# Placement of the second-exponential step relative to the next block's score products in the hand-ordered prologue of the cross-attention block

A Trainium2 kernel in Tile, reviewed for correctness before it was run.

## The reference

~~~python
import numpy as np
import jax
import jax.numpy as jnp
def _softmax(x, axis=-1):
    return jax.nn.softmax(x, axis=axis)
def _gelu(x):
    return jax.nn.gelu(x, approximate=True)
def _silu(x):
    return jax.nn.silu(x)
def _sigmoid(x):
    return jax.nn.sigmoid(x)
def _layernorm(x, axis=-1, eps=1e-05):
    m = jnp.mean(x, axis=axis, keepdims=True)
    v = jnp.var(x, axis=axis, keepdims=True)
    return (x - m) / jnp.sqrt(v + eps)
def _scatter_add(tgt, idx, src, axis=0):
    return tgt.at[idx].add(src)
def _segment_sum(src, seg, n):
    return jax.ops.segment_sum(src, seg, n)
kernel_name = 'mk_pixart_seq_d1_seqx_r2_67aa4b'
def setup_inputs(seed: int=0):
    np.random.seed(seed)
    _w = jnp.asarray
    def _rec_inputs():
        import jax
        import jax.numpy as jnp
        _rk = jax.random.key(seed)
        x = -0.0003929 + 0.9999 * jax.random.normal(jax.random.fold_in(_rk, 1), (16, 1024, 512), jnp.float32)
        _lenS = 1024 - jax.random.randint(jax.random.fold_in(_rk, 7), (16,), 0, max(1, 1024 // 4) + 1, jnp.int32)
        _lenS2 = 64 - jax.random.randint(jax.random.fold_in(_rk, 8), (16,), 0, max(1, 64 // 4) + 1, jnp.int32)
        _ctx_1024P = jax.random.normal(jax.random.fold_in(_rk, 11), (16, 16, 512), jnp.float32)
        _ctx_1024c = jax.random.dirichlet(jax.random.fold_in(_rk, 511), 0.3 * jnp.ones((16,), jnp.float32), (16, 64))
        _ctx_1024t = jnp.einsum('bsk,bkd->bsd', _ctx_1024c, _ctx_1024P)
        _ctx_1024t = _ctx_1024t * jax.lax.rsqrt(jnp.mean(jnp.square(_ctx_1024t)) + 1e-12) * 0.953939
        ctx_1024 = -1.39393e-06 + 0.999914 * (_ctx_1024t + 0.3 * jax.random.normal(jax.random.fold_in(_rk, 611), (16, 64, 512), jnp.float32))
        cond_1024 = -0.00920427 + 1.00102 * jax.random.normal(jax.random.fold_in(_rk, 12), (16, 512), jnp.float32)
        return (x, ctx_1024, cond_1024)
    x, ctx_1024, cond_1024 = _rec_inputs()
    def _L0_xcond_setup():
        import jax, jax.numpy as jnp
        import numpy as np
        EPS = 1e-05
        def _ada_ln(x, c, W_ss, b_ss):
            mu = jnp.mean(x, axis=-1, keepdims=True)
            var = jnp.mean((x - mu) ** 2, axis=-1, keepdims=True)
            h = (x - mu) / jnp.sqrt(var + EPS)
            ss = jax.nn.silu(c) @ W_ss + b_ss
            scale, bias = jnp.split(ss, 2, axis=-1)
            return (1.0 + scale)[:, None, :] * h + bias[:, None, :]
        key = jax.random.key(seed)
        ks = jax.random.split(key, 12)
        B, Lq, Lkv, H = (8, 1024, 256, 512)
        s = 0.02
        return {'x_q': jax.random.normal(ks[0], (B, Lq, H), jnp.float32), 'x_kv': jax.random.normal(ks[1], (B, Lkv, H), jnp.float32), 't_vec': jax.random.normal(ks[2], (B, H), jnp.float32), 'Wq': jax.random.normal(ks[3], (H, H), jnp.float32) * s, 'bq': jnp.zeros((H,), jnp.float32), 'Wkv': jax.random.normal(ks[4], (H, 2 * H), jnp.float32) * s, 'bkv': jnp.zeros((2 * H,), jnp.float32), 'Wp': jax.random.normal(ks[5], (H, H), jnp.float32) * s, 'bp': jnp.zeros((H,), jnp.float32), 'Wss_q': jax.random.normal(ks[6], (H, 2 * H), jnp.float32) * s, 'bss_q': jnp.zeros((2 * H,), jnp.float32), 'Wss_kv': jax.random.normal(ks[7], (H, 2 * H), jnp.float32) * s, 'bss_kv': jnp.zeros((2 * H,), jnp.float32)}
    _L0_xcond_all = _L0_xcond_setup()
    _L0_xcond_in = {k: v for k, v in _L0_xcond_all.items() if k in ('Wq', 'bq', 'Wkv', 'bkv', 'Wp', 'bp', 'Wss_q', 'bss_q', 'Wss_kv', 'bss_kv')}
    del _L0_xcond_all
    return {'x': x, 'ctx_1024': ctx_1024, 'cond_1024': cond_1024, 'L0_xcond_Wq': _L0_xcond_in['Wq'], 'L0_xcond_bq': _L0_xcond_in['bq'], 'L0_xcond_Wkv': _L0_xcond_in['Wkv'], 'L0_xcond_bkv': _L0_xcond_in['bkv'], 'L0_xcond_Wp': _L0_xcond_in['Wp'], 'L0_xcond_bp': _L0_xcond_in['bp'], 'L0_xcond_Wss_q': _L0_xcond_in['Wss_q'], 'L0_xcond_bss_q': _L0_xcond_in['bss_q'], 'L0_xcond_Wss_kv': _L0_xcond_in['Wss_kv'], 'L0_xcond_bss_kv': _L0_xcond_in['bss_kv']}
def reference(x, ctx_1024, cond_1024, L0_xcond_Wq, L0_xcond_bq, L0_xcond_Wkv, L0_xcond_bkv, L0_xcond_Wp, L0_xcond_bp, L0_xcond_Wss_q, L0_xcond_bss_q, L0_xcond_Wss_kv, L0_xcond_bss_kv):
    import jax
    import jax.numpy as jnp
    def _L0_xcond_ref(x_q, x_kv, t_vec, Wq, bq, Wkv, bkv, Wp, bp, Wss_q, bss_q, Wss_kv, bss_kv):
        import jax, jax.numpy as jnp
        import numpy as np
        EPS = 1e-05
        def _ada_ln(x, c, W_ss, b_ss):
            mu = jnp.mean(x, axis=-1, keepdims=True)
            var = jnp.mean((x - mu) ** 2, axis=-1, keepdims=True)
            h = (x - mu) / jnp.sqrt(var + EPS)
            ss = jax.nn.silu(c) @ W_ss + b_ss
            scale, bias = jnp.split(ss, 2, axis=-1)
            return (1.0 + scale)[:, None, :] * h + bias[:, None, :]
        B, Lq, H = x_q.shape
        Lkv = x_kv.shape[1]
        nh = 16
        dh = H // nh
        xq = _ada_ln(x_q, t_vec, Wss_q, bss_q)
        xkv = _ada_ln(x_kv, t_vec, Wss_kv, bss_kv)
        q = (xq @ Wq + bq).reshape(B, Lq, nh, dh)
        kv = (xkv @ Wkv + bkv).reshape(B, Lkv, 2, nh, dh)
        k = kv[:, :, 0]
        v = kv[:, :, 1]
        scores = jnp.einsum('bqhd,bkhd->bhqk', q, k) / jnp.sqrt(jnp.float32(dh))
        attn = jax.nn.softmax(scores, axis=-1)
        out = jnp.einsum('bhqk,bkhd->bqhd', attn, v).reshape(B, Lq, H)
        return x_q + (out @ Wp + bp)
    x = _L0_xcond_ref(x, ctx_1024, cond_1024, L0_xcond_Wq, L0_xcond_bq, L0_xcond_Wkv, L0_xcond_bkv, L0_xcond_Wp, L0_xcond_bp, L0_xcond_Wss_q, L0_xcond_bss_q, L0_xcond_Wss_kv, L0_xcond_bss_kv)
    return x
_drawn_inputs = setup_inputs
def setup_inputs(seed=0):
    import zlib
    import numpy as np
    out = dict(_drawn_inputs(seed))
    spreads = {'L0_xcond_bq': (0.0, 2.0),
     'L0_xcond_bkv': (0.0, 0.1),
     'L0_xcond_bp': (0.0, 0.1),
     'L0_xcond_bss_q': (0.0, 0.8),
     'L0_xcond_bss_kv': (0.0, 0.341)}
    factors = {'L0_xcond_Wq': 6.191, 'L0_xcond_Wss_q': 8.0}
    for name, (base, spread) in spreads.items():
        noise = np.random.default_rng([zlib.crc32(name.encode()), seed]).standard_normal(out[name].shape)
        drawn = base * np.exp(spread * noise) if base else spread * noise
        out[name] = jnp.asarray(drawn.astype(out[name].dtype))
    for name, factor in factors.items():
        out[name] = (out[name] * factor).astype(out[name].dtype)
    return out
~~~

## The kernel before

This version deadlocked:

~~~text
DeadlockException: Deadlock detected!
Tile s_1_1_1078 (needed by I-1125, InstTensorCopy from kernel.py::564) is waiting for a slot of tag 'big1' of pool 'big' (bufs=1); all of that tag's slots are held by s_0_1_860.
If the tiles on a line above must be live at the same time, raise bufs= for their tag or give some of them another tag.
  line 1485, in kernel: with _tile.TileContext(nc) as tc:
~~~

Parts that the change does not touch are left out, as marked.

~~~python
import math
from contextlib import ExitStack
import concourse.bass as bass
import concourse.tile as tile
from concourse import mybir
from concourse._compat import with_exitstack
from concourse.masks import make_identity
F32 = mybir.dt.float32
AF = mybir.ActivationFunctionType
ALU = mybir.AluOpType
AX = mybir.AxisListType
PSUM = bass.MemoryType.PSUM
P = 128
EPS = 1e-5
@with_exitstack
def cross_attention_block(
    ctx: ExitStack,
    tc: tile.TileContext,
    x: bass.AP,
    context: bass.AP,
    cond: bass.AP,
    w_q: bass.AP,
# ... lines 23 to 32 left out
):
    nc = tc.nc
    B, LQ, H = x.shape
    LKV = context.shape[1]
    NH = 16
    DH = H // NH
    NC = H // P
    HPC = P // DH
    TB = 512
    NT = TB // P
    BPB = LQ // TB
    NB = B * BPB
    NJ = TB // 32
    HK = LKV // 2
    SCALE = 1.0 / math.sqrt(DH)
    assert H == 512 and 2 * LKV == P and BPB == 2 and NC == 4 and HPC == 4 and B == 16
    const = ctx.enter_context(tc.tile_pool(name="const", bufs=1))
    xpool = ctx.enter_context(tc.tile_pool(name="xpool", bufs=2))
    hpool = ctx.enter_context(tc.tile_pool(name="hpool", bufs=1))
    qpool = ctx.enter_context(tc.tile_pool(name="qpool", bufs=2))
    big = ctx.enter_context(tc.tile_pool(name="big", bufs=1))
    rpool = ctx.enter_context(tc.tile_pool(name="rpool", bufs=1))
    opool = ctx.enter_context(tc.tile_pool(name="opool", bufs=1))
    kvpool = ctx.enter_context(tc.tile_pool(name="kvpool", bufs=1))
    wpool = ctx.enter_context(tc.tile_pool(name="wpool", bufs=1))
    dram = ctx.enter_context(tc.tile_pool(name="dram", bufs=2, space=bass.MemoryType.DRAM))
    small = ctx.enter_context(tc.tile_pool(name="small", bufs=3))
    ps_s = ctx.enter_context(tc.tile_pool(name="ps_s", bufs=2, space=PSUM))
    ps_m = ctx.enter_context(tc.tile_pool(name="ps_m", bufs=1, space=PSUM))
# ... lines 62 to 64 left out
    def bank(name, k=None):
# ... lines 66 to 68 left out
        return ps_m.tile([P, TB], F32, tag=f"mm{k}", name=name)
    early = opool.tile([P, NC, TB], F32, tag="ot", name="early").rearrange("p c n -> p (c n)")
# ... lines 71 to 80 left out
    GROUPS = {"A": 0, "B": 1}
    PER = B // len(GROUPS)
    def load_x(i):
        t = xpool.tile([P, NT, H], F32, tag="x", name=f"x_{i}")
# ... lines 85 to 96 left out
    def load_residual(i):
        tag = "r" if i < NB - 1 else "x"
        r = xpool.tile([P, NT, H], F32, tag=tag, name=f"r_{i}")
# ... lines 100 to 102 left out
    SS_HOMES = {
# ... lines 104 to 108 left out
    def load_scale_shift(name, w, j):
        pool, tag = SS_HOMES[name, j]
        t = pool.tile([P, NC, H], F32, tag=tag, name=f"wss_{name}_{j}")
# ... lines 112 to 118 left out
    NBR = 6 * NC
# ... lines 120 to 125 left out
    w_k_sb = big.tile([P, NC, H], F32, tag="big3", name="w_k_sb")
    wv_sums = xpool.tile([P, 4, NC // 2, H // 2], F32, tag="r", name="wv_sums")
    w_v_sb = xpool.tile([P, NC, H], F32, tag="r", name="w_v_sb")
# ... lines 129 to 136 left out
    w_q_sb = const.tile([P, NC, H], F32, name="w_q_sb")
    def load_query_weights():
        nc.sync.dma_start(w_q_sb, w_q.rearrange("(c p) o -> p c o", p=P))
    b_v_sb = opool.tile([P, H], F32, tag="s1", name="b_v_sb")
# ... lines 141 to 143 left out
    b_p_sb = const.tile([P, H], F32, name="b_p_sb")
    w_p_sb = const.tile([P, NC, H], F32, name="w_p_sb")
# ... lines 146 to 149 left out
    ident = const.tile([P, P], F32, name="ident")
    make_identity(nc, ident)
    load_biases()
    eps_sb = const.tile([P, 1], F32, name="eps_sb")
    nc.vector.memset(eps_sb, EPS)
    ln_half = const.tile([P, 1], F32, name="ln_half")
    nc.vector.memset(ln_half, -math.log(2.0))
    BW = 32
    WARM = 36
# ... lines 159 to 171 left out
    bias_t = const.tile([P, NBR], F32, name="bias_t")
# ... lines 173 to 182 left out
    def spare(name, half):
        if half == 0:
            spares[name] = ps_s.tile([P, 2, TB], F32, tag="s", name=name)
# ... lines 186 to 204 left out
    def scale_shift(name, off, h, n=1):
        rows = ssr.pop((name, h))
        pst = pss_tiles[name][1]
        if h == 0:
            ss[name] = const.tile([P, 2 * NC, BW], F32, name=f"ss_{name}")
# ... lines 210 to 223 left out
    def row_stats(mv, r):
        bs = small.tile([P, 6], F32, tag="bs", name="bs")
        nc.vector.bn_stats(bs, r)
        nc.vector.bn_aggr(mv, bs)
    def rstd_of(mv, n, apart):
        rstd = small.tile([P, 2, n], F32, tag="rstdq", name="rstdq")
        work = small.tile([P, 4, n], F32, tag="workq", name="workq")
# ... lines 231 to 250 left out
    def q_stats(i, ts=range(NT)):
        if ts[0] == 0:
            q_mv[i] = small.tile([P, NT, 2], F32, tag="mvq", name=f"mvq_{i}")
# ... lines 254 to 276 left out
    def turn(i, ts):
        if ts[0] == 0:
            ht_tiles[i] = hpool.tile([P, 4, NC, NT, 32], F32, tag="ht", name=f"ht_{i}")
# ... lines 280 to 286 left out
    def features_tile(i):
        if i in GROUPS:
            pool, tag = (big, "big0") if i == "A" else (qpool, "vb")
            t = pool.tile([P, NC, TB], F32, tag=tag, name=f"xk_{i}", bufs=1)
        else:
            t = qpool.tile([P, 4, NC, NT * 32], F32, tag="xt", name=f"xt_{i}")
# ... lines 293 to 306 left out
    def turned_features(i, t):
        if t == 0:
            features_tile(i)
        if t < 2:
            spares[i, t] = ps_s.tile([P, 2, TB], F32, tag="s", name=f"pxk_{i}_{t}")
# ... lines 312 to 361 left out
    HO, HT, HC = H // 2, TB // 2, NC // 2
# ... lines 363 to 379 left out
    def feature_sums(i, eng=nc.gpsimd, steps=range(4)):
        if i in GROUPS:
            if i not in xsums:
                pool, tag = (big, "big1") if i == "A" else (opool, "ot")
                xsums[i] = pool.tile([P, 4, HC, HT], F32, tag=tag, name=f"xk_sums_{i}")
        else:
            if "q" not in xsums:
                xsums["q"] = qpool.tile([P, 4, 2, HC, P], F32, tag="wq", name="xt_sums")
# ... lines 388 to 398 left out
    CONTEXT_BANKS = {
# ... lines 400 to 444 left out
    OUTS = {1: (0, 0, 0), 2: (1, 0, 0), 6: (0, 1, 0), 7: (1, 1, 1), 3: (0, 0, 1)}
    ADDS = {2: (1, 0, 0), 5: (0, 1, 1), 4: (1, 1, 0)}
# ... lines 447 to 457 left out
    def query_out(i, n):
        k, m, h = OUTS[n]
        if n == 2:
            qt_tiles[i] = qpool.tile([P, NC, TB], F32, tag="qt", name=f"qt_{i}", bufs=1)
# ... lines 462 to 469 left out
    K_all = {g: kvpool.tile([P, NC, TB], F32, tag=f"K{g}", name=f"K_{g}") for g in GROUPS}
    V_all = {g: kvpool.tile([P, PER, 2, P], F32, tag=f"V{g}", name=f"V_{g}") for g in GROUPS}
# ... lines 472 to 487 left out
    def value_places(i, m, h, k):
        if i not in stages:
            stages[i] = wpool.tile([P, NT, H], F32, tag="WT", name=f"stage_{i}")
# ... lines 491 to 533 left out
    def score_products(i, z):
        kt, qt = k_tiles[i // BPB], qt_tiles[i]
        pss = [ps_s.tile([P, 2, TB], F32, tag="s", name=f"ps_{i}_{z}_{e}") for e in range(2)]
# ... lines 537 to 546 left out
        if z == 0:
            m_tiles[i] = small.tile([P, 2, HPC, NJ], F32, tag="m2", name=f"m2_{i}")
# ... lines 549 to 552 left out
        s_tiles[i, z] = pool.tile([P, HPC, TB], F32, tag=tag, name=f"s_{i}_{z}")
# ... lines 554 to 572 left out
    def spread(i, src, name, other=False):
        if other:
            t = qpool.tile([P, 4, NC, NT * 32], F32, tag="xt", name=name)
            t = t.rearrange("p g c n -> p (g c n)")
        else:
            t = rpool.tile([P, HPC * TB], F32, tag="spread", name=name)
# ... lines 579 to 581 left out
    def maxima(i):
        m = small.tile([P, HPC * NJ], F32, tag="m", name=f"m_{i}")
# ... lines 584 to 590 left out
    def weights(i, z):
        s = p = s_tiles[i, z]
        if z == 1 and paired(i):
            raw_tiles[i] = s
            p = s_tiles[i, z] = big.tile([P, HPC, TB], F32, tag="big3", name=f"p_{i}")
        nc.scalar.activation(p, s, AF.Exp, scale=SCALE)
    def swapped(i):
        for g in range(2):
            at = 64 * g
            nc.sync.dma_start(s_tiles[i, 1][at : at + 32], s_tiles[i, 0][at + 32 : at + 64])
    def again(i, g):
        at = 64 * g
        nc.scalar.activation(
# ... lines 604 to 607 left out
    def sums(i, z):
        if z == 0:
            l_tiles[i] = small.tile([P, 2, HPC, NJ], F32, tag="l2", name=f"l2_{i}", bufs=1)
# ... lines 611 to 618 left out
    def inverse(i):
        v = small.tile([P, HPC * NJ], F32, tag="v", name=f"v_{i}")
# ... lines 621 to 628 left out
    def total(i):
        if 0 < i < NB - 2:
            t = qpool.tile([P, HPC, TB], F32, tag="vb", name=f"sum_{i}", bufs=1)
        else:
            pool, tag = (xpool, "x") if i else (big, "big2")
            t = pool.tile([P, HPC, TB], F32, tag=tag, name=f"sum_{i}")
        nc.gpsimd.tensor_tensor(t, s_tiles[i, 0], s_tiles[i, 1], ALU.add)
        sum_tiles[i] = t
    def row_total(i):
        lt_tiles[i] = small.tile([P, HPC, NJ], F32, tag="lt", name=f"lt_{i}")
# ... lines 639 to 645 left out
    def halves_total(i):
        lt_tiles[i] = small.tile([P, HPC, NJ], F32, tag="lt", name=f"lt_{i}")
        both(lt_tiles[i].rearrange("p r j -> p (r j)"), l_tiles.pop(i), ALU.add)
    def inverse_rows(i):
        lt = lt_tiles.pop(i)
        nc.vector.reciprocal(lt, lt)
        v = small.tile([P, NC, NJ], F32, tag="vr", name=f"vr_{i}")
        d = dram.tile([NC, 32, HPC, NJ], F32, tag="lt", name=f"ltd_{i}")
# ... lines 654 to 657 left out
    def spread_rows(i):
        v = vt_rows.pop(i).rearrange("p c j -> p (c j)")
        t = qpool.tile([P, NC, TB], F32, tag="vb", name=f"vb_{i}", bufs=1)
# ... lines 661 to 664 left out
    def divided(i):
        vb = vb_tiles.pop(i)
        pool, tag = (big, "big2") if i == NB - 2 else (opool, "ot")
        ot = pool.tile([P, NC, TB], F32, tag=tag, name=f"ot_{i}")
# ... lines 669 to 679 left out
    def mix(i, apart=True, ks=(None,) * NC):
        vt = v_tiles[i // BPB]
        if apart:
            pairs = [ps_s.tile([P, 2, TB], F32, tag="s", name=f"po_{i}_{e}") for e in range(2)]
# ... lines 684 to 712 left out
    def mixed(i, es=(0, 1)):
        if es[0] == 0:
            if i == NB - 2:
                ot = hpool.tile([P, 4, NC, NT, 32], F32, tag="ht", name=f"ot_{i}")
                ot_tiles[i] = ot.rearrange("p k c t b -> p k (c t b)")
            else:
                ot_tiles[i] = opool.tile([P, NC, TB], F32, tag="ot", name=f"ot_{i}")
# ... lines 720 to 747 left out
    def weight_sums():
        tt = nc.gpsimd.tensor_tensor
        WT = wt[0] = wpool.tile([P, 4, HC, HO], F32, tag="WT", name="WT")
# ... lines 751 to 755 left out
    b_diff = const.tile([P, HO], F32, name="b_diff")
# ... lines 757 to 770 left out
    def row_sums(i, n):
        tt = nc.gpsimd.tensor_tensor
        if n == 0:
            s1_tiles[i] = opool.tile([P, HC, HT], F32, tag="s1", name=f"s1_{i}")
            tt(s1_tiles[i], half_rows(i, 1, 0), half_rows(i, 0, 0), ALU.subtract)
            tt(half_rows(i, 1, 0), half_rows(i, 1, 1), half_rows(i, 1, 0), ALU.subtract)
        else:
            s2_tiles[i] = opool.tile([P, HC, HT], F32, tag="s2", name=f"s2_{i}")
# ... lines 779 to 833 left out
    w_k_sums = big.tile([P, 4, HC, HO], F32, tag="big2", name="w_k_sums")
    w_q_sums = qpool.tile([P, 4, HC, HO], F32, tag="wq", name="w_q_sums")
# ... lines 836 to 918 left out
    hidden("B", (1,))
    scale_shift("q", 0, 0, 2)
    context_out("A", "k", 5)
    turned_products()
    turned_scaled(0)
    hidden("B", (0,))
    turned_scaled(3)
    turned_scaled(1)
    turned_scaled(2)
    context_product("A", "k", 3)
    context_out("A", "v", 5)
    feature_sums(0, nc.gpsimd, (0,))
    hidden("B", (2,))
    load_projection_bias()
    column_sums("q", w_q_sb, w_q_sums, (2,))
    context_product("A", "v", 4)
    context_out("A", "k", 3)
    hidden("B", (3,))
    turned_features("B", 0)
    modulated("B", 0, 0, nc.vector)
    turned_features("B", 1)
    context_product("A", "v", 3)
    turned_features("B", 2)
    modulated("B", 1, 0, nc.scalar)
    feature_sums(0, nc.gpsimd, (1,))
    context_out("A", "k", 4)
    column_sums("q", w_q_sb, w_q_sums, (1,))
    query_product(0, 1)
    modulated("B", 0, 0, nc.scalar)
    query_seed(0)
    turned_features("B", 3)
    q_stats(1, (0,))
    q_stats(1, (1,))
    context_out("A", "v", 3)
    feature_sums(0, nc.gpsimd, (2,))
    q_stats(1, (2,))
    load_x(2)
    modulated("B", 0, 1, nc.scalar)
    q_stats(1, (3,))
    load_projection()
    query_product(0, 2)
    context_product("B", "k", 1)
    feature_sums(0, nc.gpsimd, (3,))
    column_sums("q", w_q_sb, w_q_sums, (3,))
    query_product(0, 6)
    modulated("B", 1, 1, nc.scalar)
    context_out("A", "v", 4)
    modulated("B", 0, 1, nc.vector)
    modulated("B", 1, 1, nc.vector)
    q_scale(1)
    modulated("B", 1, 0, nc.vector)
    query_out(0, 2)
    feature_sums("B", nc.gpsimd, (0,))
    context_out("B", "k", 1)
    hidden(1, (0,))
    feature_sums("B", nc.gpsimd, (1,))
    query_product(0, 7)
    context_product("B", "k", 2)
    feature_sums("B", nc.gpsimd, (2,))
    hidden(1, (1,))
    feature_sums("B", nc.gpsimd, (3,))
    hidden(1, (2,))
    hidden(1, (3,))
    turn(1, (0,))
    turn(1, (1,))
    turn(1, (2,))
    turn(1, (3,))
    query_out(0, 6)
    load_x(3)
    context_out("B", "k", 2)
    q_stats(2, (0,))
    query_out(0, 7)
    q_stats(2, (1,))
    move(1, two=True, ks=(0,))
    move(1, two=True, ks=(1,))
    move(1, two=True, ks=(2,))
    move(1, two=True, ks=(3,))
    q_stats(2, (2,))
    context_product("B", "k", 6)
    context_out("B", "k", 6)
    query_product(0, 5)
    query_product(0, 4)
    value_move("A", (0,))
    value_move("A", (1,))
    q_stats(2, (3,))
    query_added(0, 5)
    q_stats(3, (0,))
    q_stats(3, (1,))
    q_scale(2)
    query_product(0, 3)
    value_move("A", (2,))
    value_move("A", (3,))
    context_product("B", "k", 7)
    context_product("B", "k", 5)
    q_stats(3, (2,))
    query_added(0, 4)
    hidden(2, (0,))
    hidden(2, (1,))
    hidden(2, (2,))
    query_out(0, 3)
    context_out("B", "k", 7)
    q_stats(3, (3,))
    hidden(2, (3,))
    turn(2, (0,))
    load_x(4)
    turn(2, (1,))
    turn(2, (2,))
    scale_features(1, (0,))
    nc.gpsimd.tensor_tensor(b_diff, b_second, b_first, ALU.subtract)
    scale_features(1, (3,))
    scale_features(1, (2,))
    scale_features(1, (1,))
    feature_sums(1, nc.gpsimd, (0,))
    feature_sums(1, nc.gpsimd, (1,))
    score_products(0, 0)
    context_product("B", "k", 4)
    maximum(0, 0, 0)
    context_out("B", "k", 5)
    query_product(1, 1)
    copied(0, 0, 1)
    maximum(0, 0, 1)
    turn(2, (3,))
    copied(0, 0, 0)
    context_out("B", "k", 4)
    query_seed(1)
    q_scale(3)
    score_products(0, 1)
    maximum(0, 1, 1)
    context_product("B", "k", 3)
    maximum(0, 1, 0)
    feature_sums(1, nc.gpsimd, (2,))
    hidden(3, (3,))
    query_product(1, 2)
    context_out("B", "k", 3)
    context_product("B", "v", 1)
    query_out(1, 2)
    query_product(1, 6)
    move(2, ks=(0,))
    move(2, ks=(1,))
    move(2, ks=(2,))
    move(2, ks=(3,))
    copied(0, 1, 0)
    query_product(1, 7)
    context_out("B", "v", 1)
    maxima(0)
    copied(0, 1, 1)
    feature_sums(1, nc.gpsimd, (3,))
    context_product("B", "v", 2)
    query_out(1, 6)
    q_stats(4, (0,))
    query_out(1, 7)
    context_out("B", "v", 2)
    context_product("B", "v", 6)
    context_out("B", "v", 6)
    context_product("B", "v", 7)
    subtract(0, zs=(0,))
    q_stats(4, (1,))
    subtract(0, zs=(1,))
    hidden(3, (0,))
    hidden(3, (1,))
    weights(0, 0)
    turn(3, (0,))
    weights(0, 1)
    scale_features(2, (1,))
    total(0)
    swapped(0)
    hidden(3, (2,))
    q_stats(4, (2,))
    query_product(1, 5)
    scale_features(2, (3,))
    query_product(1, 4)
    turn(3, (1,))
    scale_features(2, (2,))
    context_product("B", "v", 5)
    query_added(1, 5)
    context_out("B", "v", 7)
    q_stats(4, (3,))
    query_added(1, 4)
    scale_features(2, (0,))
    turn(3, (2,))
    context_out("B", "v", 5)
    query_product(1, 3)
    context_product("B", "v", 4)
    load_x(5)
    turn(3, (3,))
    query_out(1, 3)
    feature_sums(2, nc.gpsimd, (0,))
    row_total(0)
    inverse_rows(0)
    move(3, ks=(0,))
    move(3, ks=(1,))
    move(3, ks=(2,))
    move(3, ks=(3,))
    score_products(1, 0)
    maximum(1, 0, 0)
    copied(1, 0, 1)
    copied(1, 0, 0)
    context_out("B", "v", 4)
    maximum(1, 0, 1)
    query_product(2, 1)
    score_products(1, 1)
    maximum(1, 1, 0)
    maximum(1, 1, 1)
    load_residual(0)
    value_move("B", (0,))
    value_move("B", (1,))
    value_move("B", (2,))
    value_move("B", (3,))
    load_residual(1)
    q_scale(4)
    context_product("B", "v", 3)
    query_seed(2)
    maxima(1)
    feature_sums(2, nc.gpsimd, (1,))
    context_out("B", "v", 3)
    feature_sums(2, nc.gpsimd, (2,))
    copied(1, 1, 0)
    copied(1, 1, 1)
    query_product(2, 2)
    query_out(2, 2)
    hidden(4, (0,))
    again(0, 0)
    again(0, 1)
    biased(0, 2)
    mix(0)
    subtract(1, zs=(0,))
    spread_rows(0)
    query_product(2, 6)
    hidden(4, (2,))
    query_out(2, 6)
    hidden(4, (1,))
    divided(0)
    row_sums(0, 0)
    q_stats(5, (0,))
    subtract(1, zs=(1,))
    weights(1, 0)
    hidden(4, (3,))
    q_stats(5, (1,))
    scale_features(3, (2,))
    turn(4, (0,))
    weights(1, 1)
    feature_sums(2, nc.gpsimd, (3,))
    query_product(2, 7)
    query_product(2, 5)
    scale_features(3, (0,))
    turn(4, (1,))
    q_stats(5, (2,))
    q_stats(5, (3,))
    query_out(2, 7)
    product(0, 1)
    added(0, 1)
    product(0, 2)
    added(0, 2)
    biased(0, 3)
    row_sums(0, 1)
    turn(4, (2,))
    total(1)
    weight_sums()
    swapped(1)
    query_added(2, 5)
    query_product(2, 4)
    query_added(2, 4)
    row_total(1)
    scale_features(3, (1,))
    query_product(2, 3)
    scale_features(3, (3,))
    q_scale(5)
    feature_sums(3, nc.gpsimd, (0,))
    load_x(6)
    feature_sums(3, nc.gpsimd, (1,))
    query_out(2, 3)
    feature_sums(3, nc.gpsimd, (2,))
    inverse_rows(1)
    product(0, 7)
    score_products(2, 0)
    product(0, 6)
    added(0, 6)
    added(0, 7)
    feature_sums(3, nc.gpsimd, (3,))
    copied(2, 0, 0)
    turn(4, (3,))
    maximum(2, 0, 1)
    maximum(2, 0, 0)
    query_product(3, 1)
    copied(2, 0, 1)
    query_seed(3)
    score_products(2, 1)
    product(0, 5)
    added(0, 5)
    query_product(3, 2)
    product(0, 4)
    product(0, 3)
    added(0, 4)
    added(0, 3)
    move(4, ks=(0,))
    move(4, ks=(1,))
    move(4, ks=(2,))
    move(4, ks=(3,))
    maximum(2, 1, 0)
    maximum(2, 1, 1)
    maxima(2)
    subtract(2, zs=(0,))
    hidden(5, (0,))
    hidden(5, (1,))
    query_product(3, 6)
    again(1, 0)
    again(1, 1)
    mix(1)
    copied(2, 1, 1)
    copied(2, 1, 0)
    spread_rows(1)
    query_out(3, 2)
    biased(1, 2)
    subtract(2, zs=(1,))
    q_stats(6, (0,))
    q_stats(6, (1,))
    divided(1)
    query_product(3, 7)
    query_out(3, 6)
    weights(2, 0)
    query_out(3, 7)
    product(1, 1)
    hidden(5, (2,))
    hidden(5, (3,))
    row_sums(1, 0)
    turn(5, (0,))
    weights(2, 1)
    scale_features(4, (1,))
    turn(5, (1,))
    added(1, 1)
    turn(5, (2,))
    query_product(3, 5)
    scale_features(4, (0,))
    load_x(7)
    query_added(3, 5)
    scale_features(4, (3,))
    product(1, 2)
    added(1, 2)
    total(2)
    query_product(3, 4)
    turn(5, (3,))
    biased(1, 3)
    scale_features(4, (2,))
    row_sums(1, 1)
    q_stats(6, (2,))
    q_stats(6, (3,))
    feature_sums(4, nc.gpsimd, (0,))
    feature_sums(4, nc.gpsimd, (1,))
    query_added(3, 4)
    query_product(3, 3)
    swapped(2)
    load_residual(2)
    q_scale(6)
    row_total(2)
    feature_sums(4, nc.gpsimd, (2,))
    product(1, 7)
    feature_sums(4, nc.gpsimd, (3,))
    inverse_rows(2)
    move(5, ks=(0,))
    move(5, ks=(1,))
    move(5, ks=(2,))
    move(5, ks=(3,))
    query_out(3, 3)
    for i in range(3, NB - 2):
        a, b, n, f = i - 1, i - 2, i + 1, i + 2
        scores(i, 0, crossed=True)
        again(a, 0)
        product(b, 6)
        added(b, 6)
        query_product(n, 1)
        query_seed(n)
        again(a, 1)
        added(b, 7)
        scores(i, 1)
        product(b, 5)
        added(b, 5)
        maxima(i)
        subtract(i)
        product(b, 4)
        if i < NB - 3:
            hidden(i + 3, (0, 1, 2))
        query_product(n, 2)
        query_out(n, 2)
        product(b, 3)
        spread_rows(a)
        if i < NB - 3:
            hidden(i + 3, (3,))
        added(b, 4)
        added(b, 3)
        biased(a, 2)
        load_residual(i)
        mix(a)
        divided(a)
        row_sums(a, 0)
        query_product(n, 6)
        weights(i, 0)
        query_out(n, 6)
        product(a, 1)
        if i + 4 < NB:
            q_stats(i + 4, (0,))
        added(a, 1)
        query_product(n, 7)
        query_out(n, 7)
        if i + 4 < NB:
            q_stats(i + 4, (1,))
        weights(i, 1)
        total(i)
        product(a, 2)
        if i < NB - 3:
            turn(i + 3, range(NT))
        added(a, 2)
        biased(a, 3)
        scale_features(f)
        row_sums(a, 1)
        if i == NB - 3:
            load_residual(NB - 1)
        swapped(i)
        query_product(n, 5)
        query_added(n, 5)
        if i + 4 < NB:
            q_stats(i + 4, (2,))
        query_product(n, 4)
        query_added(n, 4)
        if i + 4 < NB:
            q_stats(i + 4, (3,))
        query_product(n, 3)
        query_out(n, 3)
        feature_sums(f)
        product(a, 7)
        row_total(i)
        inverse_rows(i)
        if i + 3 < NB:
            move(i + 3, ks=(0,))
            if i < NB - 5:
                load_x(i + 5)
            move(i + 3, ks=(1, 2, 3))
        if i + 4 < NB:
            q_scale(i + 4)
    y, z = NB - 2, NB - 1
    residual(y - 1)
    scores(y, 0, crossed=True)
    again(y - 1, 0)
    product(y - 2, 6)
    added(y - 2, 6)
    query_product(z, 1)
    query_seed(z)
    again(y - 1, 1)
    added(y - 2, 7)
    scores(y, 1)
    product(y - 2, 5)
    added(y - 2, 5)
    maxima(y)
    subtract(y)
    query_product(z, 2)
    query_out(z, 2)
    product(y - 2, 4)
    spread_rows(y - 1)
    added(y - 2, 4)
    query_product(z, 6)
    query_out(z, 6)
    query_product(z, 7)
    query_out(z, 7)
    weights(y, 0)
    query_product(z, 5)
    query_added(z, 5)
    query_product(z, 4)
    query_added(z, 4)
    query_product(z, 3)
    query_out(z, 3)
    weights(y, 1)
    total(y)
    product(y - 2, 3)
    added(y - 2, 3)
    load_residual(y)
    scores(z, 0, crossed=True)
    mix(y - 1, apart=False, ks=(2, 3, 1, 0))
    divided(y - 1)
    row_total(y)
    inverse_rows(y)
    ring[:] = [1, 0]
    scores(z, 1)
    project(y - 1, 0)
    maxima(z)
    subtract(z)
    project(y - 1, 1)
    project(y - 1, 2, later=True)
    weights(z, 0)
    mix(y)
    spread_rows(y)
    projected(y - 1, 2)
    divided(y)
    row_sums(y, 0)
    project(y - 1, 3, later=True)
    sums(z, 0)
    projected(y - 1, 3)
    biased(z, 2)
    product(y, 1)
    added(y, 1)
    weights(z, 1)
    product(y, 2)
    added(y, 2)
    biased(z, 3)
    row_sums(y, 1)
    sums(z, 1)
    halves_total(z)
    inverse_rows(z)
    product(y, 7)
# ... lines 1426 to 1453 left out
_INS = [
# ... lines 1455 to 1468 left out
_OUTS = [((16, 1024, 512), "float32")]
def kernel(**inputs):
# ... lines 1471 to 1477 left out
    for name in _INS:
        a = _np.ascontiguousarray(inputs[name])
        arrays[f"in_{name}_dram"] = a
        args.append(nc.dram_tensor(f"in_{name}_dram", a.shape, _mybir.dt.from_np(a.dtype), kind="ExternalInput").ap())
    for i, (shape, dtype) in enumerate(_OUTS):
        dt = _mybir.dt.from_np(_np.dtype(dtype))
        args.append(nc.dram_tensor(f"out_{i}_dram", shape, dt, kind="ExternalOutput").ap())
# ... lines 1485 to 1489 left out
~~~

## The change

For paired blocks, the raw second half of the scores stays in one `big1` buffer. Its exponential goes to `big3`, a DMA swaps 32-partition quadrants, and `again` recomputes the overwritten quadrants from the raw scores. The change issues `again(0, ...)` and `again(1, ...)` before `score_products(1, 1)` and `score_products(2, 1)`. The raw scores are then finished with before the next block's second half claims the single `big1` slot, in the order the steady-state loop already uses.

~~~diff
--- before.py
+++ after.py
@@ -1115,8 +1115,10 @@
     copied(1, 0, 0)
     context_out("B", "v", 4)
     maximum(1, 0, 1)
     query_product(2, 1)
+    again(0, 0)
+    again(0, 1)
     score_products(1, 1)
     maximum(1, 1, 0)
     maximum(1, 1, 1)
     load_residual(0)
@@ -1136,10 +1138,8 @@
     copied(1, 1, 1)
     query_product(2, 2)
     query_out(2, 2)
     hidden(4, (0,))
-    again(0, 0)
-    again(0, 1)
     biased(0, 2)
     mix(0)
     subtract(1, zs=(0,))
     spread_rows(0)
@@ -1201,8 +1201,10 @@
     maximum(2, 0, 0)
     query_product(3, 1)
     copied(2, 0, 1)
     query_seed(3)
+    again(1, 0)
+    again(1, 1)
     score_products(2, 1)
     product(0, 5)
     added(0, 5)
     query_product(3, 2)
@@ -1220,10 +1222,8 @@
     subtract(2, zs=(0,))
     hidden(5, (0,))
     hidden(5, (1,))
     query_product(3, 6)
-    again(1, 0)
-    again(1, 1)
     mix(1)
     copied(2, 1, 1)
     copied(2, 1, 0)
     spread_rows(1)
~~~

## The check

The check is the build for the chip, then a run in the instruction-level simulator with its race detector on. The run must end, and the outputs must be finite and agree with the reference within bounds. The ways it can end:

A. it passes
B. a data race: two accesses to the same memory (SBUF, PSUM or DRAM) that nothing orders, a PSUM bank conflict among them
C. a semaphore race: a wait that different increments can meet, or an increment or clear that is not ordered with a wait and can change what the wait sees
D. deadlock or hang: instructions wait on each other for ever, whether the build finds the cycle, the simulator stops, or the run times out
E. NaN or inf turns up in an output or on the way
F. wrong values: finite, but they differ from the reference by more than the check allows
G. a read of memory that was never written or still holds another tile's data, or an access out of bounds
H. the build refuses the kernel: no space, an operand or instruction that the hardware rules do not allow, or a check of the builder such as low-precision accumulation
I. the chip stops the program with an error

## The review, before the run

**1. Slot `big1` (bufs=1), the reported deadlock.**
`weights(i, 1)` sets `raw_tiles[i] = s` and puts the exponential in a `big3` tile. The raw tile therefore lives until `again(i, 1)`.

In the old text `copied(1, 1, *)` stood ahead of `again(0, *)`. A ScalarE copy in that group would hold back `again`, which is written behind it on the same engine in this hand-ordered kernel.

The order is now `weights(0, 1)`, `total(0)`, `swapped(0)`, `again(0, 0)`, `again(0, 1)`, `score_products(1, 1)`, `copied(1, 1, *)`. The last visible reader of `s_0_1` thus precedes the first writer of `s_1_1`, whether that writer sits in `score_products` or in `copied`.

Block 2 is the same, with `again(1, *)` before `score_products(2, 1)`. In the loop, `again(a, 0)` and `again(a, 1)` precede `scores(i, 1)`, and the tail runs `again(y - 1, 1)` before `scores(y, 1)`.

**2. Are the inputs of the moved calls ready?**
- `again(0)` needs `raw_tiles[0]`, and it overwrites part of the first-half tile after `swapped(0)` and `total(0)` have read it. All three calls stand well before `score_products(1, 0)`.
- `again(1)` needs `weights(1, 1)`, `total(1)` and `swapped(1)`. All precede `score_products(2, 0)`.
- None of the calls now crossed (`maximum`, `value_move`, `q_scale`, `feature_sums`, `hidden`, `product(0, ...)`, `move(4)`, `subtract(2, zs=(0,))` and others) names the scores of the moved block. Tile derives the semaphores for the swap DMA and the ScalarE writes.

**3. Slot `big3`.**
- `w_k_sb`: the last visible context product for B's k precedes `weights(0, 1)`.
- `p_0` ends at `mix(0)`, before `weights(1, 1)`. `p_1` ends at `mix(1)`, before `weights(2, 1)`.
- In the loop `mix(a)` precedes `weights(i, 1)`.

**4. `big0`/`big2`.**
The tag choice for `s_i_0` is hidden, but `s_1_0` cannot share a slot with `s_0_0`, which `mix(0)` reads later. Alternating `big0`/`big2` fits: `sum_0` in `big2` ends at `row_total(0)`, before `score_products(1, 0)`. `mix(0)` precedes `score_products(2, 0)`, and `mix(1)` precedes `scores(3, 0)`.

**5. `vb` (bufs=1).**
The order is `xk_B`, `vb_0` (`spread_rows(0)`, read by `divided(0)`), `sum_1`, `vb_1`, `sum_2`, and each is consumed before the next is written.

**6. PSUM `ps_s` (two slots).**
- `score_products(1, 1)` takes both slots after `copied(1, 0, *)`. `mix(0)` takes them after `copied(1, 1, *)`.
- `mix(1)` is issued before `copied(2, 1, *)` and must wait for both slots. The copies need the earlier `score_products(2, 1)` and `big1`, which `again(1, 1)` has freed. They need nothing after `mix(1)` on TensorE, so there is no cycle.

**7. Other slots.**
- `qt`: `score_products(1, 1)` and `(2, 1)` precede `query_out(2, 2)` and `query_out(3, 2)`.
- `ot`: `product(0, 3)` precedes `divided(1)`.
- `ht`: each `move` precedes the next `turn`.
- `r`: `load_residual(1)` may wait for `context_product("B", "v", 3)`, which does not depend on it.

**8. Values.**
The same operations run on the same data. The swap moves first-half quadrants 1 and 3 into `p`, and `again` refills the first-half tile from raw scores. No shape, dtype or size changes, so memory use and instruction legality are as before. Nothing new is read unwritten.

**Least trust.**
The tail. `weights(y, 1)` stands before `mix(y - 1)`, and `scores(z, 1)` before `mix(y)`. If `paired(y)` were true, `p_y` would need `big3` while `p_{y-1}` holds it. If the last block also used `big1`, `s_31_1` would wait on `mix(y)`. No `swapped(y)` or `again(y)` exists, so `y` looks unpaired, and free homes remain (`big3` is free after `mix(y - 1)`). The hidden tag lines must agree, and the earlier build stopped too soon to prove it.

A 0.72, B 0.03, C 0.01, D 0.14, E 0.01, F 0.05, G 0.02, H 0.01, I 0.01.

Forecast: A.

## The result

The version read memory that it had not written, or went out of bounds.

~~~text
RuntimeError: Attempt to read data for sbuf tensor stage_B_930 (id: 100) accessed memory that's potentially conflicting with
  - stage_A_345 (line 490, id: 41)
~~~

## The repair

A later version passed the same check. Against the failing version:

~~~diff
--- before.py
+++ after.py
@@ -1116,29 +1116,29 @@
     context_out("B", "v", 4)
     maximum(1, 0, 1)
     query_product(2, 1)
     again(0, 0)
     again(0, 1)
     score_products(1, 1)
     maximum(1, 1, 0)
     maximum(1, 1, 1)
     load_residual(0)
-    value_move("B", (0,))
-    value_move("B", (1,))
     value_move("B", (2,))
     value_move("B", (3,))
     load_residual(1)
     q_scale(4)
     context_product("B", "v", 3)
     query_seed(2)
     maxima(1)
     feature_sums(2, nc.gpsimd, (1,))
     context_out("B", "v", 3)
+    value_move("B", (0,))
+    value_move("B", (1,))
     feature_sums(2, nc.gpsimd, (2,))
     copied(1, 1, 0)
     copied(1, 1, 1)
     query_product(2, 2)
     query_out(2, 2)
     hidden(4, (0,))
     biased(0, 2)
     mix(0)
     subtract(1, zs=(0,))
~~~

## Which parts matter

Each of these was run through the same check:

- only the part of the repair at lines 1125 to 1126 (from `value_move("B", (0,))`) of the failing version: read memory that it had not written, or went out of bounds ("RuntimeError: Attempt to read data for sbuf tensor V_B_132 (id: 21) accessed memory that's uninitialized")
- only the part of the repair at lines 1136 to 1136 (from `feature_sums(2, nc.gpsimd, (2,))`) of the failing version: read memory that it had not written, or went out of bounds, as before

## Why

**The fault.** `stage_B` is read before its last part is written. The relevant calls for group B's values stand in this order in the failing version:

- `context_out("B", "v", n)` for n = 1, 2, 6, 7, 5 and 4, the last just before `maximum(1, 0, 1)`;
- `value_move("B", (0,))` to `value_move("B", (3,))`, from line 1125;
- `context_product("B", "v", 3)`, then `context_out("B", "v", 3)`.

So the seventh output is issued after all four moves. The message names `stage_B_930` as the tensor being read. Its allocation is `stages[i] = wpool.tile([P, NT, H], F32, tag="WT", name=f"stage_{i}")`, line 490, the line the tool gives for `stage_A_345`. `wpool` has `bufs=1`, so both stages use one slot. Bytes that `stage_B` has not yet written there still belong to `stage_A`, and the simulator refuses to read them.

Tile does not repair this order. It derives dependencies from the code order, and a read issued before a write cannot depend on that write. The later `context_out` can only be made to wait for the earlier moves.

**Where it came from.** The earlier text has the same order of `value_move("B", ...)` and `context_out("B", "v", 3)`. That version stopped with a deadlock over `big1`, so the read was not reached. Moving the `again` calls took the kernel past that deadlock. It neither made this fault nor touched it, and the passing version keeps the `again` calls where the change put them.

**The repair.** Two edits work together.

- The calls for `(0,)` and `(1,)` are removed at lines 1125 to 1126. That part alone fails with `V_B_132` "uninitialized". These calls are therefore what writes some part of `V_B` that is read later.
- The same two calls are inserted after `context_out("B", "v", 3)`. That part alone fails as before, because the early calls are still there and still read too soon.

Together they pass. This is a cure and not a silenced check: the moves now come after the output that was missing, and still before `weight_sums()`, which takes the `WT` tag next. `value_move("B", (2,))` and `value_move("B", (3,))` stay where they were, and the run passes, so they do not need the last output.

Neither of the two edits is enough alone, as the two partial runs show.

**What is not settled.** The bodies of `value_move`, `context_out` and `context_product` are left out. That `context_out("B", "v", 3)` is the missing writer is inferred: it is the only group-B value output between the old and the new position. `OUTS[3]`, `(0, 0, 1)`, fits a first half along `m`, but its use by `context_out` is not shown. The runs do not separate `(0,)` from `(1,)`, so it is open whether both, or only one, read the unwritten part.

## On a chip

On a chip the fault would probably do harm: the move would copy into `V_B` whatever the shared slot then held, most likely `stage_A` data, and the attention output of blocks that use it would be finite but wrong. This rests on the code (`wpool` with `bufs=1` and the call order) and on the tool message. No run on a chip is shown, and no skill page describes a guard on such a read.

## The review in hindsight

The forecast was A, and G was given 0.02. What went wrong is the scope. "None of the calls now crossed (`maximum`, `value_move`, ...) names the scores of the moved block" and "Nothing new is read unwritten." are not refuted by the result, but both test only what the change disturbs. The forecast assumed that the calls which did not move were already in a sound order.

Nothing supported that. The earlier version had deadlocked at the build, so no later check had vouched for the rest of the order. The review said as much of the tail ("the earlier build stopped too soon to prove it") but did not apply it to the prologue.

The slot counts leave out `wpool`, whose tag `WT` with `bufs=1` serves `stage_A`, `stage_B` and `WT`. The review even named `context_product("B", "v", 3)` beside `load_residual(1)`; in the code that product comes after `load_residual(1)`, which itself follows the four moves. Listing the `context_out("B", "v", n)` calls against the `value_move("B", ...)` calls would have shown one output after the moves. For group A every visible value output comes before its moves. The bodies were left out, so the pairing could only be suspected.

The review's reading of `big1` held: the build got past the deadlock.

## What to carry to other kernels

When a change removes a deadlock found at the build, review the whole kernel again, because that version never reached a run, so its reads and writes have not been checked in the simulator. In hand-ordered code, list for each staging tile every call that writes a part and every call that reads it, and see that the last needed write stands before the read. Tile orders dependent accesses as they are written in the code, so it cannot save a read issued too early. The unwritten part of a slot shared through one tag with `bufs=1` may then still hold the previous tile's bytes.
